# A change to a kernel

A Trainium2 kernel in Tile. Each change is traced through the code before it is run; then its result is given, and at the end why.

## The inputs

The reference program's inputs, by name, type and shape:

~~~text
L0_attn_hidden_states: float32 [8, 512, 256]
L0_attn_attention_mask: float32 [4, 256]
L0_attn_rel_embeddings: float32 [128, 256]
L0_attn_Wq: float32 [256, 256]
L0_attn_bq: float32 [256]
L0_attn_Wk: float32 [256, 256]
L0_attn_bk: float32 [256]
L0_attn_Wv: float32 [256, 256]
L0_attn_bv: float32 [256]
L0_attn_Wo: float32 [256, 256]
L0_attn_bo: float32 [256]
L0_attn_ln_scale: float32 [256]
L0_attn_ln_bias: float32 [256]
L0_ffn_W1: float32 [1024, 256]
L0_ffn_b1: float32 [1024]
L0_ffn_W2: float32 [256, 1024]
L0_ffn_b2: float32 [256]
L0_ffn_scale: float32 []
L1_attn_Wqkv: float32 [768, 256]
L1_attn_bqkv: float32 [768]
L1_attn_Wproj: float32 [256, 256]
L1_attn_bproj: float32 [256]
L1_ffn_router_weight: float32 [32, 256]
L1_ffn_router_bias: float32 [32]
L1_ffn_gate_w: float32 [32, 128, 256]
L1_ffn_up_w: float32 [32, 128, 256]
L1_ffn_down_w: float32 [32, 256, 128]
L1_ffn_shared_gate_w: float32 [256, 256]
L1_ffn_shared_up_w: float32 [256, 256]
L1_ffn_shared_down_w: float32 [256, 256]
~~~

## The kernel

This version passes the check below. Parts that the changes do not touch are left out, as marked.

~~~python
from collections import deque
from contextlib import ExitStack
from functools import partial
import numpy as np
import concourse.bass as bass
import concourse.tile as tile
from concourse import mybir
from concourse._compat import with_exitstack
from concourse.masks import make_identity
F32 = mybir.dt.float32
I32 = mybir.dt.int32
U32 = mybir.dt.uint32
# ... lines 13 to 15 left out
PSUM = bass.MemoryType.PSUM
DRAM = bass.MemoryType.DRAM
P = 128
B, S, H = 8, 512, 256
NT = S // P
NK = H // P
NH, HD = 16, 16
# ... lines 23 to 39 left out
def _batch_norm_stats(nc, pool, tiles, eps, mhalf):
    n = len(tiles)
    mv = pool.tile([P, n, 2], F32, tag=f"mv{n}", name="mv")
    for i, t in enumerate(tiles):
# ... lines 44 to 57 left out
        on = self.pattern[self.n % len(self.pattern)]
# ... lines 59 to 63 left out
def _transpose_rows(nc, psum, evac, outT, tiles, ident):
    n = len(tiles)
    for k in range(NK):
        pt = psum.tile([P, S], F32, tag="misc", name="pt")
        for i, t in enumerate(tiles):
            nc.tensor.transpose(pt[:, i * P : (i + 1) * P], t[:, k * P : (k + 1) * P], ident)
        evac(outT[:, k, :], pt[:, : n * P])
def _l0_attention(nc, tc, a, x, ident, mhalf, carry, prefetch):
    with ExitStack() as ctx:
# ... lines 73 to 77 left out
        ps_t = pool("a_pst", 2, space=PSUM)
# ... lines 79 to 91 left out
        with tc.tile_pool(name="a_pos", bufs=1) as pp:
# ... lines 93 to 122 left out
            def normalized(pool, b):
                stats = []
                def measure():
                    stats.extend(_batch_norm_stats(nc, pool, [x[b][:, t, :] for t in range(NT)], 1e-5, mhalf))
# ... lines 127 to 144 left out
            for n, c in enumerate((P - 1, 0)):
                f = pp.tile([P, NH, HD], F32, tag=f"end{n}", name=f"end{n}")
                position_keys(lambda k: relT[:, k, c : c + 1].to_broadcast([P, P]), f)
                ends.append(f)
# ... lines 149 to 159 left out
            for (w, name), e0 in (((wq, "bq"), HD), ((wk, "bk"), HD + 2)):
                for n, f in enumerate(ends):
# ... lines 162 to 170 left out
            for n, (name, e) in enumerate((("bq", HD + 2), ("bq", HD + 3), ("bk", HD), ("bk", HD + 1))):
# ... lines 172 to 174 left out
                for g in range(NG):
                    c = NG * n + g
                    nc.tensor.matmul(
                        pb[:, c : c + 1],
                        row[:, 4 * g : 4 * g + 4, :].rearrange("p h e -> p (h e)"),
                        ident[:, 0:1],
# ... lines 181 to 186 left out
        sb = pool("a_sb", 2)
        vs = [wp.tile([P, NT, H], F32, tag=f"v{n}", name=f"v{n}") for n in range(2)]
        winc = []
        for n in range(2 * NT):
            w = wp.tile([P, 2, S], F32, tag=f"winc{n}", name=f"winc{n}")
            nc.gpsimd.memset(w, 0.0)
            winc.append(w)
        ctx_ps = ps_c.tile([P, S], F32, tag="ctx", name="ctx_ps")
        nc.vector.memset(ctx_ps, 0.0)
        def near(i):
            lo, hi = max(0, i - 1), min(NT, i + 2)
            return lo, hi, (lo - i + 1) * P, (hi - i + 1) * P
        steps = [(b, g, i, p) for b in range(B) for g in range(NG) for i in range(NT) for p in range(2)]
        sm, wins, totals = {}, {}, {}
# ... lines 201 to 204 left out
        def later(steps, *fs):
            side.extend((now + steps, f) for f in fs)
        def misc(name):
            if now < 0:
                return ps_t.tile([P, S], F32, tag="pst", name=name)
            return ps_m.tile([P, S], F32, tag="misc", name=name)
        def turn(b, k):
            pt = misc("pt")
            for t in range(NT):
                nc.tensor.transpose(pt[:, t * P : (t + 1) * P], xns[b % 2][:, t, k * P : (k + 1) * P], ident)
# ... lines 215 to 217 left out
            for k in range(NK):
                nc.tensor.matmul(
                    pv[:, :H], xnT[:, k, t * P : (t + 1) * P], wv[:, k, :], start=k == 0, stop=k == NK - 1
                )
            nc.vector.tensor_tensor(vs[b % 2][:, t, :], pv[:, :H], rows["bv"], ALU.add)
        def project(b, g):
            sm[b, g] = out = [sb.tile([P, S], F32, tag=f"sm{n}", name=f"sm{n}") for n in range(4)]
            def half(w, n, scale):
                pq = misc("pq")
                for k in range(NK):
                    nc.tensor.matmul(
                        pq,
                        w[:, k, 4 * g : 4 * g + 4, :].rearrange("p h e -> p (h e)"),
                        xnT[:, k, :],
                        start=k == 0,
                        stop=k == NK - 1,
                    )
                for m in (n, n + 1):
                    nc.scalar.activation(out[m], pq, AF.Identity, bias=bias[:, m, g : g + 1], scale=scale)
            return [partial(half, wq, 0, -SCALE), partial(half, wk, 2, 1.0)]
        def heads(p):
            return [slice(32 * r, 32 * r + 32) for r in (2 * p, 2 * p + 1)]
        def strips(u, between=None):
            b, g, i, p = steps[u]
            s = sm[b, g]
            pas = [ps_a.tile([P, S], F32, tag="psa", name="pa") for j in range(2)]
            for t, (src, pos) in enumerate(((s[0], posc), (s[2], posp))):
                for pa, rs in zip(pas, heads(p)):
                    nc.tensor.matmul(
                        pa[:, t * W : (t + 1) * W], src[rs, i * P : (i + 1) * P], pos[rs, g, :], start=True, stop=True
                    )
                if t == 0 and between is not None:
                    between()
            st = sb.tile([P, 4, W], F32, tag="strip", name="strip")
            for j in range(2):
                nc.scalar.copy(st[:, 2 * j : 2 * j + 2, :].rearrange("p t w -> p (t w)"), pas[j])
            own = sb.tile([P, 2, 2, P], F32, tag="own", name="own", bufs=3)
            nc.gpsimd.tensor_tensor(
                own,
                aside.unsqueeze(2).to_broadcast([P, 2, 2, P]),
                st[:, :, W - 1 : W].rearrange("p (j t) o -> p t j o", t=2).to_broadcast([P, 2, 2, P]),
                ALU.mult,
            )
            d = shift[u % NSHIFT]
            nc.sync.dma_start(
                bass.AP(d.tensor, d.offset + P + 1, [[2 * W, P], [2 * W * P, 4], [1, W - 1]]), st[:, :, : W - 1]
            )
            wc = winc[u % (2 * NT)]
            wk_ = sb.tile([P, 2, WIN], F32, tag="winp", name="winp", bufs=8)
            def read():
                lo, hi, c0, c1 = near(i)
                for t, dst in ((1, wk_[:, :, c0:c1]), (0, wc[:, :, lo * P : hi * P])):
                    nc.sync.dma_start(
                        dst,
                        bass.AP(
                            d.tensor,
                            d.offset + t * 2 * W * P + P + c0,
                            [[2 * W - 1, P], [4 * W * P, 2], [1, c1 - c0]],
                        ),
                    )
            def add():
                for t, dst in ((1, wk_[:, :, P : 2 * P]), (0, wc[:, :, i * P : (i + 1) * P])):
                    nc.gpsimd.tensor_tensor(dst, dst, own[:, t], ALU.add)
            reads.append(read)
            adds.append(add)
            if len(reads) > 1:
                reads.pop(0)()
            if len(adds) > 2:
                adds.pop(0)()
            wins[u] = wc, wk_
        def products(n):
            b, g, i, p = steps[n]
            s = sm[b, g]
            scs = [ps_s.tile([P, S], F32, tag="pss", name="sc") for j in range(2)]
            cut = i * P
            def part(side_, c0, c1):
                for sc, rs in zip(scs, heads(p)):
                    nc.tensor.matmul(
                        sc[:, c0:c1], s[side_][rs, cut : cut + P], s[2 + side_][rs, c0:c1], start=c0 == 0, stop=False,
                        skip_group_check=True,
# ... lines 298 to 316 stand in the diff
            low = sb.tile([P, 1], F32, tag="low", name="low", bufs=6)
            nc.vector.tensor_tensor_reduce(e, sc, wins[n][0][:, j, :], 1.0, -LOW, ALU.add, ALU.min, low)
# ... lines 319 to 332 stand in the diff
            for m in range(NT):
                for r, et in enumerate(ets):
                    h = 4 * g + r
                    nc.tensor.matmul(
                        ctx_ps[32 * r : 32 * r + HD, i * P : (i + 1) * P],
                        v[:, m, HD * h : HD * h + HD],
                        et[:, m * P : (m + 1) * P],
                        start=m == 0,
                        stop=m == NT - 1,
                        skip_group_check=True,
                    )
            if i < NT - 1:
                return
            c = sb.tile([P, S], F32, tag="c", name="c", bufs=2)
            nc.scalar.copy(c, ctx_ps)
            rec = sb.tile([P, NT, 4], F32, tag="rec", name="rec")
            nc.vector.reciprocal(rec, totals.pop((b, g)))
            wide = sb.tile([P, NT, P], F32, tag="wide", name="wide", bufs=1)
            nc.gpsimd.tensor_copy(
                wide.rearrange("p i (r e) -> p i r e", e=32), rec.unsqueeze(3).to_broadcast([P, NT, 4, 32])
            )
            later(3, partial(divide, b, c, wide))
            if g == NG - 1:
                out, measure, norm = finish(b)
                if b == B - 1:
                    rest.extend([*[partial(out, t) for t in range(NT)], measure, norm])
                else:
                    later(3, *[partial(out, t, misc, sb) for t in range(NT)])
                    later(9, partial(measure, misc, sb))
                    later(12, partial(norm, misc, sb))
        def divide(b, c, wide):
            spread = ps_m.tile([P, S], F32, tag="misc", name="spread")
            for i in range(NT):
                nc.tensor.transpose(spread[:, i * P : (i + 1) * P], wide[:, i, :], ident)
            cn = carry.tile([P, S], F32, tag="cn", name="cn", bufs=5)
            nc.vector.tensor_tensor(cn, c, spread, ALU.mult)
            cns[b].append(cn)
        def finish(b):
            xn = xns[b % 2]
            stats = []
            def out(t, bank, pool):
                po = bank("po")
                for g in range(NG):
                    nc.tensor.matmul(
                        po[:, :H], cns[b][g][:, t * P : (t + 1) * P], wo[:, g, :], start=g == 0, stop=g == NG - 1
                    )
                nc.vector.tensor_tensor(xn[:, t, :], xn[:, t, :], po[:, :H], ALU.add)
                nc.gpsimd.tensor_tensor(xn[:, t, :], xn[:, t, :], rows["bo"], ALU.add)
            def measure(bank, pool):
                stats.extend(_batch_norm_stats(nc, pool, [xn[:, t, :] for t in range(NT)], 1e-7, mhalf))
            def norm(bank, pool):
                for t in range(NT):
                    _normalize(nc, xn[:, t, :], xn[:, t, :], *stats, t)
                    nc.gpsimd.tensor_tensor(xn[:, t, :], xn[:, t, :], rows["ln_scale"], ALU.mult)
                    nc.gpsimd.tensor_tensor(xn[:, t, :], xn[:, t, :], rows["ln_bias"], ALU.add)
                    nc.gpsimd.tensor_tensor(x[b][:, t, :], x[b][:, t, :], xn[:, t, :], ALU.add)
            return out, measure, norm
        with tc.manual_schedule():
            for f in [partial(turn, 0, k) for k in range(NK)] + project(0, 0):
                f()
            for u in range(AHEAD):
                strips(u)
                if u:
                    values(0, u - 1)
            es, ets = None, deque()
            for now in range(len(steps) + 3):
                n = now
                if n < len(steps):
                    b, g, i, p = steps[n]
                    if (i, p) == (0, 0):
                        totals[b, g] = sb.tile([P, NT, 4], F32, tag="totals", name="totals", bufs=3)
                        if g in (0, NG - 1):
                            while side:
                                side.popleft()[1]()
                        if g + 1 < NG:
                            urgent.extend(project(b, g + 1))
                        elif b + 1 < B:
                            urgent.extend(project(b + 1, 0))
                            later(0, *[partial(values, b + 1, t) for t in range(NT)])
                        if g == NG - 2 and b + 1 < B:
                            measure, norm = normalized(sb, b + 1)
                            later(1, measure)
                            later(3, norm, *[partial(turn, b + 1, k) for k in range(NK)])
                    scs, parts = products(n)
                    parts.pop(0)()
                    more = parts.pop() if parts else None
                    if n + AHEAD < len(steps):
                        strips(n + AHEAD, more)
                    else:
                        if more is not None:
                            more()
# ... lines 424 to 436 stand in the diff
                if urgent:
                    urgent.popleft()()
                elif side and side[0][0] <= n:
                    side.popleft()[1]()
                for f in prefetch.get(n - len(steps), ()):
                    f(misc, sb)
            while side:
                side.popleft()[1]()
    return rest
class _FFN:
    def __init__(self, nc, tc, a, x, ident, mhalf, carry, dram, rows):
        self.nc, self.tc, self.a, self.x, self.ident, self.mhalf = nc, tc, a, x, ident, mhalf
        self.carry, self.rows = carry, rows
        self.evac = _Evacuate(nc)
        self.b1 = carry.tile([P, NF], F32, tag="b1", name="b1")
        self.b2 = carry.tile([P, H], F32, tag="b2", name="b2")
        self.scale = carry.tile([P, 1], F32, tag="scale", name="scale")
        self.token_rows = [dram.tile([16, H], F32, tag=f"token_rows{n}", name=f"token_rows{n}") for n in range(2)]
        self.xn, self.xnT, self.stats, self.w = {}, {}, {}, {}
    def constants(self, *_):
        nc, a = self.nc, self.a
        nc.sync.dma_start(self.b1, a["b1_col"])
        nc.sync.dma_start(self.b2, a["b2"].partition_broadcast(P))
        nc.sync.dma_start(self.scale, a["lora_scale"].partition_broadcast(P))
    def load(self, *_):
        nc, a = self.nc, self.a
        self.w1 = self.carry.tile([P, NK, FF], F32, tag="w1", name="w1")
        nc.sync.dma_start(self.w1, a["w1T"].rearrange("(k p) m -> p k m", p=P))
    def load2(self, *_):
        nc, a = self.nc, self.a
        self.w2 = self.carry.tile([P, NF, H], F32, tag="w2", name="w2")
        nc.sync.dma_start(self.w2, a["w2T"].rearrange("(k p) m -> p k m", p=P))
    def prefetch(self):
        return {
            -200: [self.constants],
            -12: [self.load],
            -8: [partial(self.measure, 0)],
            -6: [partial(self.norm, 0)],
            -5: [partial(self.turn, 0, 0)],
            -4: [partial(self.turn, 0, 1)],
            0: [self.load2],
        }
    def measure(self, b, bank, pool):
        self.stats[b] = _batch_norm_stats(
            self.nc, pool, [self.x[b][:, t, :] for t in range(NT)], 1e-5, self.mhalf
        )
    def norm(self, b, bank, pool):
        nc = self.nc
        xn = self.xn[b] = (pool if b else self.carry).tile([P, NT, H], F32, tag="xn" if b else "xn0", name="xn")
        for t in range(NT):
            _normalize(nc, xn[:, t, :], self.x[b][:, t, :], *self.stats[b], t)
            if t == 0:
                nc.sync.dma_start(self.token_rows[b % 2], xn[1:17, 0, :])
    def spread(self, b, pool):
        even = pool.tile([P, 8, H], F32, tag="even", name="even")
        self.nc.sync.dma_start(
            even, self.token_rows[b % 2].rearrange("(i two) c -> two i c", two=2)[0].partition_broadcast(P)
        )
        w1 = pool.tile([P, NK, FF], F32, tag="w1b", name="w1b")
        w2 = pool.tile([P, NF, H], F32, tag="w2b", name="w2b")
        self.w[b] = even, w1, w2
    def turn(self, b, k, bank, pool):
        nc = self.nc
        if k == 0:
            self.xnT[b] = (pool if b else self.carry).tile([P, NK, S], F32, tag="xnT" if b else "xnT0", name="xnT")
        xnT = self.xnT[b]
        pt = bank("pt")
        for t in range(NT):
            nc.tensor.transpose(pt[:, t * P : (t + 1) * P], self.xn[b][:, t, k * P : (k + 1) * P], self.ident)
        self.evac(xnT[:, k, :], pt)
        if k == NK - 1:
            self.odd = self.carry.tile([P, NK, 8], F32, tag="odd", name="odd", bufs=2)
            nc.vector.tensor_scalar(self.odd, xnT[:, :, 2:17:2], self.scale, None, ALU.mult)
    def fold(self, b, n):
        nc = self.nc
        even, w1, w2 = self.w[b]
        for i in range(4):
            if n < 2:
                cols = slice(i * H, (i + 1) * H)
                nc.vector.scalar_tensor_tensor(
# ... lines 517 to 528 left out
    def run(self, rest, after):
        nc, tc, x, rows = self.nc, self.tc, self.x, self.rows
        with ExitStack() as ctx:
# ... lines 532 to 538 left out
            def bank(name):
# ... lines 540 to 556 left out
            def fill(n):
                part = slice(n * NS // B, (n + 1) * NS // B)
                to = rows.rearrange("(s p) c -> p s c", p=P)[:, part]
                filled.append(nc.sync.dma_start(to, empty.unsqueeze(1).to_broadcast([P, NS // B, ROW])))
                if n == B - 1:
                    with nc.allow_non_contiguous_dma(reason="a column of rows"):
                        filled.append(
# ... lines 564 to 567 left out
            with tc.manual_schedule():
# ... lines 569 to 573 left out
                for b in range(B):
                    hT = sb.tile([P, NF, S], F32, tag="hT", name="hT")
                    for f in range(NF):
                        hidden(b, f)
                        if rest:
                            rest.pop(0)(bank, sb)
# ... lines 580 to 590 left out
                        if f == 0:
                            self.measure(b + 1, bank, sb)
                        elif f == 2:
                            self.norm(b + 1, bank, sb)
                            self.spread(b + 1, sb)
                            fill(b)
                        elif f in (4, 5):
                            self.turn(b + 1, f - 4, bank, sb)
# ... lines 599 to 610 left out
class _L1Inputs:
# ... lines 612 to 633 left out
    def norm(self, u):
        rstd, shift = self.stats.pop(u)
        xl = self.xl[u] = self.wp.tile([P, NT, H], F32, tag="xl", name="xl")
        for t, rows in enumerate(_halves(self.x, u)):
# ... lines 638 to 642 left out
        self.engine, self.last = engine, None
# ... lines 644 to 648 left out
def _l1(nc, tc, a, x, out, ident, mhalf, rows, results, filled, inputs, early):
    U = B
    seen = lambda u: 4 if u % 4 < 2 else 8
    with ExitStack() as ctx:
# ... lines 653 to 655 left out
        sb = routing.enter_context(tc.tile_pool(name="m_sb", bufs=2, side="right"))
# ... lines 657 to 660 left out
        ps_o = routing.enter_context(tc.tile_pool(name="m_pso", bufs=1, space=PSUM))
# ... lines 662 to 665 left out
        for half in range(2):
            s = slice(half * P, (half + 1) * P)
# ... lines 668 to 673 left out
            shared.append((gate, up, down))
# ... lines 675 to 683 left out
        rb, before, earlier, pages = (consts[n] for n in ("router_bias", "before", "earlier", "pages"))
# ... lines 685 to 702 left out
        def scatter(group, to, index, source, last):
# ... lines 704 to 712 left out
            scattered[group].append(ins)
            return ins
        waiting = deque()
        def pace():
            for _ in range(min(2, len(waiting))):
# ... lines 718 to 723 left out
        prods, sums, sc, softs, values, turned = {}, {}, {}, {}, {}, {}
# ... lines 725 to 732 left out
        def turn1(u, c):
# ... lines 734 to 736 left out
            for t in range(NT):
                nc.tensor.transpose(pt[:, t * P : (t + 1) * P], inputs.xl[u][:, t, c * P : (c + 1) * P], ident)
# ... lines 739 to 773 left out
        def summed(u, g):
            ps = quick("ps")
            for c in range(NK):
                for j in range(4):
                    nc.tensor.matmul(
# ... lines 779 to 783 left out
                        skip_group_check=True,
# ... lines 785 to 787 left out
        def scored(u, g):
            if g == 0:
                sc[u] = ap.tile([P, 8, NT * NH], F32, tag="sc", name="sc")
            pt = quick("pts")
            for t in range(NT):
                nc.tensor.transpose(pt[:, t * P : (t + 1) * P], sums[u, g][:, t * P : (t + 1) * P], ident)
            nc.scalar.copy(
                sc[u][:, 4 * g : 4 * g + 4, :].rearrange("p j (t h) -> p t j h", h=NH),
                pt.rearrange("p (t j e) -> p t j e", t=NT, e=32)[:, :, :, :NH],
            )
        def softmax1(u):
            s = sc[u][:, : seen(u), :]
# ... lines 800 to 803 left out
        def softmax2(u):
            s = sc[u][:, : seen(u), :]
# ... lines 806 to 809 left out
        def weighted(u, m):
            n, r = of_row(u, m)
            values[u, m] = w = ap.tile([P, NT, H], F32, tag="value", name="value", bufs=3)
            vec.tensor_tensor(
# ... lines 814 to 816 left out
                sc[u][:, m, :].rearrange("p (r c) -> p r c", r=2).unsqueeze(3).to_broadcast([P, 2, 2 * NH, HD]),
                ALU.mult,
            )
        def gathered(u, m):
            if m == 0:
                turned[u] = [ps_o.tile([P, S], F32, tag=f"pso{c}", name=f"ao{c}") for c in range(NK)]
            w, last = values.pop((u, m)), m == seen(u) - 1
            for c, ps in enumerate(turned[u]):
                for t in range(NT):
                    nc.tensor.matmul(
                        ps[:, t * P : (t + 1) * P],
                        w[:, t, c * P : (c + 1) * P],
                        ident,
                        start=m == 0 and t == 0,
                        stop=last,
                        is_transpose=True,
                        skip_group_check=True,
                    )
            if last:
                aoT = ap.tile([P, NK, S], F32, tag="aoT", name="aoT")
                for c, ps in enumerate(turned[u]):
                    nc.scalar.copy(aoT[:, c, :], ps)
                turned[u] = aoT
# ... lines 840 to 846 left out
        def projected(u, r):
            po = slow("po")
            for j in range(2):
                t = 2 * r + j
                for c in range(NK):
                    nc.tensor.matmul(
                        po[:, j * H : (j + 1) * H],
                        turned[u][:, c, t * P : (t + 1) * P],
# ... lines 855 to 863 left out
        def norm2(u):
# ... lines 865 to 868 left out
            for t, part in enumerate(_halves(x, u)):
# ... lines 870 to 874 left out
        def turn2(u):
            xT[u] = sb.tile([P, NK, S], F32, tag="xT", name="xT", bufs=1)
            for c in range(NK):
                pt = quick("pt2")
                for t in range(NT):
                    nc.tensor.transpose(pt[:, t * P : (t + 1) * P], xn[u][:, t, c * P : (c + 1) * P], ident)
# ... lines 881 to 905 left out
            same = sb.tile([P, NT, 4, 4], F32, tag="same", name="same", bufs=1)
# ... lines 907 to 954 left out
            more = sb.tile([NE, 1], F32, tag="more", name="more")
# ... lines 956 to 972 left out
        def send(u):
# ... lines 974 to 977 left out
            for i in range(4):
                nc.tensor.matmul(by[:, i, :], tab[:, i : i + 1].to_broadcast([NE, P]), ident[:NE, :NE], start=True, stop=True)
# ... lines 980 to 1011 left out
            for t in range(NT):
                for i in range(TOPK):
                    waiting.append(
                        partial(scatter, "rows", rows, slot[:, t, i : i + 1].bitcast(U32), pay[:, t, i, :], NS * P - 1)
                    )
        def hidden(u, half):
            gate, up, _ = shared[half]
# ... lines 1019 to 1046 left out
        def experts():
# ... lines 1048 to 1057 left out
            for c, width in enumerate((P, NS - P)):
                nc.tensor.matmul(
                    ps[:, c * P : c * P + width],
                    index[:, c : c + 1].to_broadcast([P, P]),
                    ident[:, :width],
# ... lines 1063 to 1068 left out
        def at(time, f, *args):
            events.append((time, len(events), partial(f, *args)))
        def hop(f, *args, first, then):
            made = []
            def begin():
                made.append(f(*args))
# ... lines 1075 to 1153 left out
        with tc.manual_schedule():
            for _, _, f in events:
# ... lines 1156 to 1162 left out
        ps_t = pool("m_pst", 2, space=PSUM)
# ... lines 1164 to 1170 left out
        def numbers(s):
            _, found = nc.values_load_multi_w_load_instructions(
# ... lines 1173 to 1178 left out
            return dict(enumerate(found, s))
        def spread(r):
            pt = ps_r.tile([P, S], F32, tag="psr", name="ptr")
            for k in range(NK):
                nc.tensor.transpose(pt[:, k * P : (k + 1) * P], r[:, k * P : (k + 1) * P], ident)
# ... lines 1184 to 1197 left out
        def turned_hidden(hid):
            pt = ps_t.tile([P, S], F32, tag="pst", name="pth")
            nc.tensor.transpose(pt[:, :P], hid, ident)
# ... lines 1201 to 1236 left out
        def finish(b, s):
            sent = scattered["results"][-16:]
            for t in range(NT):
                beside.setdefault(s + 3 + 3 * t, []).append(partial(gather, b, t, sent))
                for part in range(3):
                    beside.setdefault(s + 8 + 3 * t + part, []).append(partial(add, b, t, part))
            for r in range(2):
                beside.setdefault(s + 22 + r, []).append(partial(put, b, (r,)))
        with tc.manual_schedule():
            tiles, which, rTs, made, hidTs = {}, {}, {}, {}, {}
            weights = lambda s: store[:, bass.ds(which[s], 1), :].rearrange("p e c -> p (e c)")
            for s in range(TILES):
                tiles[s] = fetch(s)
            for s in range(-3, NS):
# ... lines 1251 to 1254 left out
                if 0 <= s + 2 < NS:
                    if (s + 2) % 8 == 0:
                        which.update(numbers(s + 2))
                    made[s + 2] = expert_hidden(weights(s + 2), rTs.pop(s + 2))
# ... lines 1259 to 1262 left out
                result(weights(s), tiles.pop(s), hidTs.pop(s))
# ... lines 1264 to 1278 left out
def decoder_kernel(ctx: ExitStack, tc: tile.TileContext, a: dict, out: bass.AP):
    nc = tc.nc
    keep = ctx.enter_context(tc.tile_pool(name="keep", bufs=1))
    x = []
    for b in range(B):
        x.append(keep.tile([P, NT, H], F32, tag=f"x{b}", name=f"x{b}"))
    nc.scalar.dma_start(x[0], a["x"][0].rearrange("(t p) c -> p t c", p=P))
    ident = keep.tile([P, P], F32, tag="ident", name="ident")
    make_identity(nc, ident)
# ... lines 1288 to 1292 left out
    with ExitStack() as carried:
        carry = carried.enter_context(tc.tile_pool(name="carry", bufs=1))
        ffn = _FFN(nc, tc, a, x, ident, mhalf, carry, dram, rows)
        rest = _l0_attention(nc, tc, a, x, ident, mhalf, carry, ffn.prefetch())
        with tc.tile_pool(name="early", bufs=1, side="right") as early:
# ... lines 1298 to 1300 left out
            _l1(nc, tc, a, x, out, ident, mhalf, rows, results, filled, inputs, early)
# ... lines 1302 to 1306 left out
def _constants():
    onehot = np.zeros((2, P, W), np.float32)
    j = np.arange(W - 1)
    for t, r in enumerate((127 - j, j - 127)):
# ... lines 1311 to 1321 left out
    tiles = np.arange(NB).reshape(B // 2, 2, 2, 2).transpose(2, 0, 1, 3).reshape(NB)
    before = (i[None, :] < i[:, None]).astype(np.float32).reshape(16)
# ... lines 1324 to 1388 left out
~~~

## The check

Each version is built for the chip and then run in the instruction-level simulator with its race detector on. The run must end, and the outputs must be finite and agree with the reference within bounds. A version can fail by a data race, a semaphore race, a deadlock, NaN or inf, wrong values, a read of memory that it has not written, or a refusal by the build. The simulator fills memory that was never written with NaN and refuses most reads of bytes that still belong to an earlier tile. Tile gives a tile its slot at its first write; tiles of one tag take their slots in the order in which the code first writes them, while other ready work may be reordered; a deadlock over slots is found when the kernel is built.

## Change 1, to the kernel above

~~~diff
--- before.py
+++ after.py
@@ -298,19 +298,21 @@
                     )
             parts = [partial(part, side_, c0, c1) for side_, c0, c1 in ((0, 0, cut), (1, cut, S)) if c0 < c1]
             return scs, parts
-        def near_keys(n, j, sc):
+        halves = [(j, slice(64 * (j ^ f), 64 * (j ^ f) + 64)) for f in range(2) for j in range(2)]
+        def near_keys(n, scs):
             i = steps[n][2]
             lo, hi, c0, c1 = near(i)
             for m in range(lo, hi):
-                nc.tensor.matmul(
-                    sc[:, m * P : (m + 1) * P],
-                    wins[n + 2 * (m - i)][1][:, j, (i - m + 1) * P : (i - m + 2) * P],
-                    ident,
-                    start=False,
-                    stop=m == hi - 1,
-                    is_transpose=True,
-                    skip_group_check=True,
-                )
+                for q, (j, rs) in enumerate(halves):
+                    nc.tensor.matmul(
+                        scs[j][:, m * P + rs.start : m * P + rs.stop],
+                        wins[n + 2 * (m - i)][1][rs, j, (i - m + 1) * P : (i - m + 2) * P],
+                        ident[rs, rs],
+                        start=False,
+                        stop=m == hi - 1 and q >= 2,
+                        is_transpose=True,
+                        skip_group_check=True,
+                    )
         def weights(n, j, sc):
             b, g, i, p = steps[n]
             e = sb.tile([P, S], F32, tag="e", name="e", bufs=4)
@@ -319,14 +321,20 @@
             r = 2 * p + j
             nc.scalar.activation(e, e, AF.Exp, bias=low, scale=-1.0, accum_out=totals[b, g][:, i, r : r + 1])
             return e
-        def turned(e):
-            et_ps = ps_t.tile([P, S], F32, tag="pst", name="et_ps")
+        def turned(es):
+            banks = [ps_t.tile([P, S], F32, tag="pst", name="et_ps") for _ in es]
             for m in range(NT):
-                ms = slice(m * P, (m + 1) * P)
-                nc.tensor.transpose(et_ps[:, ms], e[:, ms], ident)
-            et = sb.tile([P, S], F32, tag="et", name="et", bufs=6)
-            nc.vector.tensor_copy(et, et_ps)
-            return et
+                for j, rs in halves:
+                    nc.tensor.transpose(
+                        banks[j][:, m * P + rs.start : m * P + rs.stop],
+                        es[j][rs, m * P : (m + 1) * P],
+                        ident[rs, rs],
+                    )
+            ets = []
+            for bank in banks:
+                ets.append(sb.tile([P, S], F32, tag="et", name="et", bufs=6))
+                nc.vector.tensor_copy(ets[-1], bank)
+            return ets
         def weigh(n, ets):
             b, g, i, _ = steps[n]
             v = vs[b % 2]
@@ -424,13 +432,11 @@
                         for todo in (reads, adds):
                             if todo:
                                 todo.pop(0)()
-                    new = []
-                    for j in range(2):
-                        near_keys(n, j, scs[j])
-                        new.append(weights(n, j, scs[j]))
+                    near_keys(n, scs)
+                    new = [weights(n, j, scs[j]) for j in range(2)]
                 if n <= len(steps):
                     if es:
-                        ets.extend(turned(e) for e in es)
+                        ets.extend(turned(es))
                     es = new
                 if n % 2 and len(ets) >= 4:
                     weigh(n - 3, [ets.popleft() for _ in range(4)])
~~~

### Trace

1. The hunks in order.
 - Hunk 1a adds `halves`. It expands to (0, 0:64), (1, 64:128), (0, 64:128), (1, 0:64).
 - Hunk 1b changes `near_keys` to take both score banks `scs`. Each 128-row transpose becomes two 64-row ones. It touches the `pss` banks, the `winp` windows and `ident`.
 - Hunk 2 changes `turned` to take both `e` tiles. It holds two `pst` banks together, then makes two `et` tiles.
 - Hunk 3 changes the caller: both banks get their near keys, then `weights` runs twice, then `ets.extend(turned(es))`.

2. Shapes. For q=1, the data is `wins[...][1][64:128, 1, 128 columns]`, so 64 partitions by 128. The identity is `ident[64:128, 64:128]`, a diagonal block and therefore itself an identity. The output is 128 partitions by 64 columns, at `m*P+64 : m*P+128`. Element out[c, r] takes in[64+r, c], which is the old column m*P+64+r. Both operands start at partition 64, a legal row-tile start. For j=0, q=0 fills columns 0:64 and q=2 fills 64:128. For j=1, q=1 and q=3 fill both halves. Every column is written once, so the values match the old transposes.

3. Do the accumulation bits survive? `products` opens each bank with `start=c0 == 0` and covers 0:512: for i=0 one part of 512 columns; for i=2 the parts are 0:256 and 256:512; for i=3 they are 0:384 and 384:512. `near_keys` follows with `start=False`. An fp32 transpose adds where the bit is set, and every column was written first, so the halves add. `stop=m == hi - 1 and q >= 2` is met by q=2 for bank 0 and q=3 for bank 1, the last write to each. In `turned`, each plain transpose overwrites its own columns. If it clears the bank's bits, the data stays, and nothing accumulates there. Values close.

4. Can the two `pst` banks stall? `ps_t = pool("a_pst", 2, space=PSUM)` has two slots. At one trip the first writes are q=0 into bank 0 and q=1 into bank 1. Their previous holders are released by `nc.vector.tensor_copy(ets[-1], bank)` of the previous trip, which needs only earlier PE work. Startup also uses this tag through `misc`, but those tiles are evacuated before the main loop needs them. No cycle follows.

5. The `et` and `e` counts. At n=1 `ets` holds 2, at n=2 it holds 4, at n=3 it holds 6 and `weigh` pops 4. At n=4 it holds 4, at n=5 it holds 6 and 4 go. The peak of 6 equals `bufs=6`. For `e`, two new tiles are written while the two of the previous step wait for `turned`; that is 4 with `bufs=4`. At n=len(steps), `turned(es)` takes the last pair, then `es = new` repeats the old form. These counts are unchanged by the edit.

6. Who writes the operands first? `wins[n + 2 * (m - i)][1]` is the same tile, now read by halves, after the same DMA and gpsimd add. `es[j]` is written in full by `weights` one trip earlier. `scs[j]` is read by `weights` only after all halves are issued. Tile's dependency on the tile orders that read against the PE. No unwritten read arises.

7. Row tiles. The Trainium skill's PSUM page says different row tiles may not write the same PSUM bank at the same time, that software must ensure it, and that such writes raise a collision or give wrong sums. Tile gives two TensorE instructions queue order only, which does not suffice across row tiles; the stated safe form is one PSUM tile per row tile. The old kernel kept to that: `heads(p)` sends rows 32r to one `pa` or `sc` each, and the old near keys used all 128 rows, overlapping everything.

8. Does the interleave in `halves` keep this inside one call? The stream is (bank 0, rows 0:64), (bank 1, rows 64:128), (bank 0, rows 64:128), (bank 1, rows 0:64). Neighbours always differ in bank. q=2 shares rows with q=1, so it streams behind q=1, which started after q=0. Next m, q=0 shares rows with q=3, issued after q=2. With equal 64-column lengths this keeps overlap off one bank. It is an order by timing and by an intervening instruction, and no semaphore stands between q=0 and q=2. The TensorE page supports starts and ends in program order, which helps but does not state that q=0 has finished when q=2 starts.

9. What stands before the first q=0? Take a tail step, where `n + AHEAD < len(steps)` is false, with p=1 and i=3. `more` is part(1, 384, 512): scs[0] from rows 64:96, then scs[1] from rows 96:128, each 128 columns. Next on the PE is q=0: scs[0], rows 0:64, columns 256:320. It shares no rows with either preceding matmul, and its bank equals that of the matmul two back. The TensorE page describes row tiles starting about 4 ns apart. The old full-row transpose overlapped rows 64:96 and could not run beside that matmul. A wait for the window DMA is possible but, several steps ahead, is likely already met.

10. In steady trips, two `pa` matmuls of W columns stand between `more` and q=0. Their rows depend on AHEAD, whose line is left out, so this pair is not decided. `turned` starts after waits for its banks and has only the pattern of step 8.

11. Weighing. Shapes, values, bits, slots and deadlock close. What remains is two row tiles writing one bank with nothing but queue order: inside `halves` by a careful alternation, and between `more` and the first near key with no such protection. Whether the detector counts row tiles as concurrent is not shown, so a pass stays quite possible. If a fault is met, a PSUM bank conflict in `near_keys` is expected first.

Verdict before the run: it fails with a data race (chance of passing: 50 in 100).

### Result

The version failed with a data race.

~~~text
PsumBankConflict: PSUM bank conflict (core 0): PE WRITE(sc_447) and the earlier PE WRITE(sc_447) both use PSUM bank 2, partitions 0-31, and nothing orders them: the earlier instruction is PE instruction #77 and engine PE is only synchronized with PE instructions through #68. PSUM collision: two Tensor Engine matmuls from different row tiles (stationary operands at SBUF partitions 0 and 64, tiling mode 64x128) write the same PSUM bank quadrant (partitions 0-127 and 0-127) without ordering. The PE array runs different row tiles of one tiling mode concurrently; on trn2 this is NRT error 1004 (PSUM_COLLISION) at 4 or more fp32 columns per matmul and silently wrong sums at 1-2 columns.
Prior Instruction I-468 :  PE Matmult wait:S[Pool_49]>=33 out=[dt.float32@sc_447_set:[[512, 128], [1, 64]]] in=[dt.float32@ident_67_set:[[128, 64], [1, 64]], dt.float32@winp_359_set+128:[[768, 64], [1, 128]]] start_tensor_calc=False stop_tensor_calc=False is_transpose=True tile_size=(64, 128) tile_position=(0, 0) 
Current Instruction I-470 :  PE Matmult out=[dt.float32@sc_447_set+64:[[512, 128], [1, 64]]] in=[dt.float32@ident_67_set+8256:[[128, 64], [1, 64]], dt.float32@winp_359_set+49280:[[768, 64], [1, 128]]] start_tensor_calc=False stop_tensor_calc=False is_transpose=True tile_size=(64, 128) tile_position=(64, 0) 
~~~

## Trying a fix

Step 8 found this: I-468 is q=0 (`ident_67_set`, row tile 0) and I-470 is q=2 (+8256, row tile 64), both on `sc_447`, bank 2, synchronized only through #68. `turned` repeats the slip; there, each row tile can own a bank, but each score bank needs both halves.

~~~diff
--- before.py
+++ after.py
@@ -299,16 +299,16 @@
             parts = [partial(part, side_, c0, c1) for side_, c0, c1 in ((0, 0, cut), (1, cut, S)) if c0 < c1]
             return scs, parts
-        halves = [(j, slice(64 * (j ^ f), 64 * (j ^ f) + 64)) for f in range(2) for j in range(2)]
+        halves = [slice(0, 64), slice(64, P)]
         def near_keys(n, scs):
             i = steps[n][2]
             lo, hi, c0, c1 = near(i)
             for m in range(lo, hi):
-                for q, (j, rs) in enumerate(halves):
-                    nc.tensor.matmul(
-                        scs[j][:, m * P + rs.start : m * P + rs.stop],
-                        wins[n + 2 * (m - i)][1][rs, j, (i - m + 1) * P : (i - m + 2) * P],
-                        ident[rs, rs],
+                for j, sc in enumerate(scs):
+                    nc.tensor.matmul(
+                        sc[:, m * P : (m + 1) * P],
+                        wins[n + 2 * (m - i)][1][:, j, (i - m + 1) * P : (i - m + 2) * P],
+                        ident,
                         start=False,
-                        stop=m == hi - 1 and q >= 2,
+                        stop=m == hi - 1,
                         is_transpose=True,
                         skip_group_check=True,
@@ -323,17 +323,14 @@
             return e
         def turned(es):
-            banks = [ps_t.tile([P, S], F32, tag="pst", name="et_ps") for _ in es]
-            for m in range(NT):
-                for j, rs in halves:
-                    nc.tensor.transpose(
-                        banks[j][:, m * P + rs.start : m * P + rs.stop],
-                        es[j][rs, m * P : (m + 1) * P],
-                        ident[rs, rs],
-                    )
-            ets = []
-            for bank in banks:
-                ets.append(sb.tile([P, S], F32, tag="et", name="et", bufs=6))
-                nc.vector.tensor_copy(ets[-1], bank)
-            return ets
+            banks = [ps_t.tile([P, S], F32, tag="pst", name="et_ps") for _ in halves]
+            for j, e in enumerate(es):
+                for m in range(NT):
+                    c = (j * NT + m) * 64
+                    for bank, rs in zip(banks, halves):
+                        nc.tensor.transpose(bank[:, c : c + 64], e[rs, m * P : (m + 1) * P], ident[rs, rs])
+            et = sb.tile([P, 2, NT, P], F32, tag="et", name="et", bufs=3)
+            for bank, rs in zip(banks, halves):
+                nc.vector.tensor_copy(et[:, :, :, rs], bank.rearrange("p (j m r) -> p j m r", j=2, m=NT))
+            return [et[:, j, :, :].rearrange("p m r -> p (m r)") for j in range(2)]
         def weigh(n, ets):
             b, g, i, _ = steps[n]
~~~

Near keys return to full-row transposes, which the passing kernel used, while `turned` keeps paired 64-row tiles, each owning one bank until the vector copies release it. Three paired `et` tiles take the space of six single ones, and `weigh` pops two pairs together. The remaining risks are the regrouped copy's access pattern and a conflict between other row tiles that the first message hid; both look small. Chance of passing: 86 in 100.

The patched version passed the check.

The run confirms that no unordered pair is left for the check; the patched version was not run on a chip. The fault is cured rather than hidden, and no order is added. `near_keys` gives up its 64-row split, while `turned` keeps it with one row tile per bank. The hunk in `turned` was not tested alone, and the failing run named no pair there.

## Why change 1 failed

The rule comes from the message and the Trainium skill's PSUM page: different row tiles of one tiling mode may not write one bank quadrant without ordering, and queue order is not enough. Before the change, each near key and each transpose in `turned` used all 128 rows, so no second row tile of that mode existed. Whether rows shared with q=1 would hold q=2 back on a chip is not settled.

The trace in hindsight. The verdict was right. Steps 7 and 8 decided it, with the row-tile rule and the finding that "no semaphore stands between q=0 and q=2".

Not borne out: step 8's "this keeps overlap off one bank" gave no order that the check accepts. Step 11 then ranked the pairs wrongly: it called the alternation "careful" and gave "no such protection" only to the pair of `more` and the first near key. The reported pair lies inside `halves`, at `i` = 0, where `products` makes one part and `more` is None. The pair with `more` is a 32-row tile before a 64-row one, while the message speaks of one tiling mode. The failing run stopped before it, and the patched version no longer contains it.

The result settles step 11's doubt whether the detector counts row tiles as concurrent. Step 4's startup claim rested on left-out lines, and step 10 left its pair open because of one.

To carry over. When TensorE matmuls or transposes are split over row tiles, check that no two row tiles of one tiling mode write the same PSUM bank and quadrant without an order between them; queue order does not count as ordering for this checker, and neither does alternating banks between the tiles.
